# Two graph attention layers, a feed-forward block and product-key memory attention

A Trainium2 kernel in raw Bass, and a series of changes to it. Each change is traced through the code, then its result is given.

The kernel handles 2048 rows as 16 tiles of 128 rows, with one instruction stream per engine and named semaphores between the streams. SP loads weights and adjacency tiles, and Pool builds constants, adds a bias and gathers table rows into a ring of four slots. PE does the transposes and matmuls into the eight banks of ps, ACT evaluates exponentials, logarithms, squares and copies out of ps, and DVE does the norms, masks, top-16 searches and weighted row sums. In the last stage, for each of 8 heads, DVE picks 16 table rows per token, sums the gathered rows into kv, and PE and ACT run causal attention over kv. DVE orders its own dependent instructions by counting completions on dve_done and waiting for the count in settle().

## The inputs

The reference program's inputs, by name, type and shape:

~~~text
x: float32 [2048, 128]
adj: int32 [2048, 2048]
L0_gnn_W_gcn: float32 [127, 127]
L0_gnn_W_att: float32 [128, 128]
L0_gnn_a_att: float32 [256, 1]
L0_ffn_weight: float32 [128, 128]
L0_ffn_bias: float32 [128]
L1_gnn_W: float32 [128, 128]
L1_gnn_a: float32 [256, 1]
L1_ffn_Wq_pk: float32 [128, 1024]
L1_ffn_pk_keys: float32 [2, 128, 8, 64]
L1_ffn_Wq: float32 [128, 1024]
L1_ffn_keys_table: float32 [131072, 128]
L1_ffn_values_table: float32 [131072, 128]
L1_ffn_Wo: float32 [1024, 128]
~~~

## The kernel

This version passes the check below. Parts that the changes do not touch are left out, as marked.

~~~python
from contextlib import ExitStack
import concourse.bass as bass
from concourse import mybir
F32 = mybir.dt.float32
BF16 = mybir.dt.bfloat16
I32 = mybir.dt.int32
U32 = mybir.dt.uint32
ALU = mybir.AluOpType
ACT = mybir.ActivationFunctionType
X = mybir.AxisListType.X
P = 128
N = 2048
T = N // P
D = 128
G = 4
GT = T // G
GC = N // G
HEADS = 8
NKEY = 128
TOPK = 16
DK = D // 2
NKV = NKEY * NKEY
QSCALE = float(D) ** -0.5
LN_EPS = 1e-5
MASK_FILL = -9e15
CAUSAL_FILL = -1e30
LOWEST = -3.0e38
ARC_MIN = 1.0 + 1e-7
ARC_ROOT = 4.8828128e-4
NORM2_MIN = 1e-30
MIN_NORM = 1e-15
LNS_EPS = 1e-8
ALPHA = 0.2
RING = 4
QUARTERS = 4
QK = TOPK // QUARTERS
AHEAD = 4
ROW_SLOTS = (3, 6)
OUT_BANKS = ((0, 1, 5, 6), (1, 5, 6))
TURN_BANKS = (2, 3, 4)
GROUPS = [(0, 1), (1, 4), (4, 8), (8, 12), (12, 16)]
GROUP_AT = {13: 0, 23: 1, 43: 2, 58: 3}
QUERY_AT = {15: 0, 25: 1, 37: 2, 50: 3}
SIM_AT = {17: 0, 27: 1, 39: 2, 52: 3}
ELU_AT = {7: 0, 17: 1, 34: 2, 50: 3}
NORM_AT = {10: 0, 20: 1, 37: 2, 55: 3}
BEST_AT = {32: 0, 46: 1, 60: 2}
EARLY_ELU_AT = {28: 0, 44: 1, 60: 2}
WIDE_BANKS = (1, 2, 3, 0)
STAIRS = [(0, 1, 16), (1, 1, 8), (2, 2, 5), (4, 4, 3), (8, 8, 1)]
NCAND = sum(n * w for _, n, w in STAIRS)
class Count:
    def __init__(self):
        self.n = 0
    def one(self):
        self.n += 1
        return 1
def build(nc, x_d, adj_d, wg_d, watt_d, aatt_d, wffn_d, bffn_d, wgat_d, agat_d, wpkq_d, pkk_d, table_d, wo_d, out_d):
    with ExitStack() as ctx:
        def sb(name, shape, dt=F32):
            return ctx.enter_context(nc.sbuf_tensor(name, shape, dt))
        def sem(name):
            return ctx.enter_context(nc.semaphore(name))
        ps = ctx.enter_context(nc.psum_tensor("ps", [P, 8, 512], F32))
# ... lines 65 to 83 left out
        def prow_of(layer, t):
            s = t % ROW_SLOTS[layer]
            return prow[:, s, :] if s < 3 else stagedf[:, s - 3, :]
        kv = work[:, 0:2 * N].rearrange("p (t c) -> p t c", t=T)
        kT = work[:, 2 * N:3 * N]
        prob = work[:, 3 * N:5 * N].rearrange("p (s n) -> p s n", s=2)
        ident = sb("ident", [P, P])
        causal = sb("causal", [P, P])
        iota = sb("iota", [P, NCAND])
        wcat = sb("wcat", [P, 2 * D])
        wg, wga = wcat[:, 0:D], wcat[:, D:2 * D]
        w12 = sb("w12", [P, 2, 2])
        sraw = sb("sraw", [P, T, 2])
        s2c = sb("s2c", [P, T])
        watt = sb("watt", [P, D])
# ... lines 99 to 143 left out
        psum_row = sb("psum_row", [P, 4])
        prec = sb("prec", [P, 4])
        oT = sb("oT", [P, P])
        in_w, in_wg, in_adj = sem("in_w"), sem("in_wg"), [sem(f"in_adj{i}") for i in range(3)]
        in_x = [sem(f"in_x{i}") for i in range(G)]
        fold_full, fold_sb, norm_ok = sem("fold_full"), sem("fold_sb"), sem("norm_ok")
        u_full, u_copied, squares_ok, elu_ok = sem("u_full"), sem("u_copied"), sem("squares_ok"), sem("elu_ok")
        s_raw, s2c_ok, factor_ok, bias_ok = sem("s_raw"), sem("s2c_ok"), sem("factor_ok"), sem("bias_ok")
        abs_full, sig_ok = sem("abs_full"), sem("sig_ok")
        const_pool = sem("const_pool")
        wg_zero, const_ok, sign_ok = sem("wg_zero"), sem("const_ok"), sem("sign_ok")
        staged_free, dve_done = sem("staged_free"), sem("dve_done")
        to_act, from_act = sem("to_act"), sem("from_act")
        rows_ready, tr_full, tr_sb = sem("rows_ready"), sem("tr_full"), sem("tr_sb")
        prep_sb = sem("prep_sb")
        abs_ready, sgn_full, sgn_sb = sem("abs_ready"), sem("sgn_full"), sem("sgn_sb")
        t_ready, v_ready, lr_ready = sem("t_ready"), sem("v_ready"), sem("lr_ready")
        p_ready, p_used, pt_full, pt_sb = sem("p_ready"), sem("p_used"), sem("pt_full"), sem("pt_sb")
        hp_full, hp_free = sem("hp_full"), sem("hp_free")
        h_full, h_sb, s2_full, s2_sb = sem("h_full"), sem("h_sb"), sem("s2_full"), sem("s2_sb")
        bank7_free, act_ln = sem("bank7_free"), sem("act_ln")
        head_in, head_used, wo_in, wo_used = sem("head_in"), sem("head_used"), sem("wo_in"), sem("wo_used")
        qp_full, qp_sb, sim_full, sim_sb, sim_free = sem("qp_full"), sem("qp_sb"), sem("sim_full"), sem("sim_sb"), sem("sim_free")
        best_ready, wexp_ready, rows_full = sem("best_ready"), sem("wexp_ready"), sem("rows_full")
        gathered = [[sem(f"gathered{i}_{q}") for q in range(QUARTERS)] for i in range(RING)]
        slot_free = sem("slot_free")
# ... lines 170 to 175 left out
        def _(sp):
# ... lines 177 to 179 left out
            for t in range(T):
                if t >= 3:
                    sp.wait_ge(staged_free, t - 2)
                sp.dma_start(staged[:, t % 3, :], adj_d[t * P:(t + 1) * P, :]).then_inc(in_adj[t % 3], 16)
            def load_head(h):
                sp.dma_start(wpkq[:, :], wpkq_d[h]).then_inc(head_in, 16)
                sp.dma_start(keyd[0:DK, 0:NKEY], pkk_d[h, 0:DK, :]).then_inc(head_in, 16)
                sp.dma_start(keyd[DK:2 * DK, NKEY:2 * NKEY], pkk_d[h, DK:2 * DK, :]).then_inc(head_in, 16)
            sp.wait_ge(const_ok, 1)
            load_head(0)
            sp.dma_start(wo[:, :], wo_d[0]).then_inc(wo_in, 16)
# ... lines 191 to 204 left out
        def _(pool):
            nc.gpsimd.memset(wg, 0.0).then_inc(wg_zero, 1)
            nc.gpsimd.memset(keyd[:, :], 0.0).then_inc(const_pool, 1)
            nc.gpsimd.memset(ident[:, :], 0.0).then_inc(const_pool, 1)
            nc.gpsimd.memset(causal[:, :], 0.0).then_inc(const_pool, 1)
            nc.gpsimd.memset(hoff[:, :], 0.0).then_inc(const_pool, 1)
            pool.wait_ge(const_pool, 4)
            nc.gpsimd.affine_select(out=ident[:, :], in_=ident[:, :], compare_op=ALU.not_equal, fill=1.0,
                                    base=0, pattern=[[-1, P]], channel_multiplier=1).then_inc(const_pool, 1)
            nc.gpsimd.affine_select(out=causal[:, :], in_=causal[:, :], compare_op=ALU.is_ge, fill=CAUSAL_FILL,
                                    base=0, pattern=[[-1, P]], channel_multiplier=1).then_inc(const_pool, 1)
            nc.gpsimd.iota(iota[:, :], pattern=[[1, NCAND]], base=0, channel_multiplier=0,
                           allow_small_or_imprecise_dtypes=True).then_inc(const_pool, 1)
            pool.wait_ge(const_pool, 7)
            pool.sem_inc(const_ok, 1)
            for g in range(G):
                pool.wait_ge(norm_ok, G + g + 1)
                part = xs[:, g * GT:(g + 1) * GT, :]
                nc.gpsimd.tensor_tensor(part, part, bffn[:, :].unsqueeze(1).to_broadcast([P, GT, D]), ALU.add).then_inc(bias_ok, 1)
            def gather(t):
                pool.wait_ge(rows_full, 1)
                pool.sem_inc(rows_full, -1)
                pool.wait_ge(slot_free, 1)
                pool.sem_inc(slot_free, -1)
                for k in range(TOPK):
# ... lines 230 to 237 left out
        def _(dve):
            v = nc.vector
            c = Count()
            S = [sc[:, i, :] for i in range(24)]
            def bc(a, w):
                return a.unsqueeze(2).to_broadcast([P, T, w])
            def ask():
                dve.wait_ge(from_act, 1)
                dve.sem_inc(from_act, -1)
            def moments(lo, hi):
                for t in range(lo, hi):
                    v.bn_stats(stats[:, t, :], xs[:, t, :]).then_inc(dve_done, c.one())
            def variance(lo, hi):
                dve.wait_ge(dve_done, c.n)
                for t in range(lo, hi):
                    v.bn_aggr(mv[:, t, :], stats[:, t, :]).then_inc(dve_done, c.one())
                dve.wait_ge(dve_done, c.n)
                v.tensor_scalar(S[0][:, lo:hi], mv[:, lo:hi, 1], LN_EPS, None, ALU.add).then_inc(to_act, 1)
            def inverse(lo, hi):
                var, tmp, r = S[0][:, lo:hi], S[1][:, lo:hi], S[2][:, lo:hi]
# ... lines 258 to 284 left out
            dve.wait_ge(norm_ok, G)
            v.tensor_scalar(S[5], xn[:, :, 0], ARC_MIN, None, ALU.max).then_inc(dve_done, c.one())
            dve.wait_ge(dve_done, c.n)
            v.tensor_scalar(S[6], S[5], 1.0, None, ALU.subtract).then_inc(dve_done, c.one())
            dve.wait_ge(dve_done, c.n)
            v.scalar_tensor_tensor(S[4], S[5], 1.0, S[6], ALU.add, ALU.mult).then_inc(dve_done, c.one())
            dve.wait_ge(in_w, 16 * 7)
            v.scalar_tensor_tensor(wabs[:, :], wffn[:, :], -1.0, wffn[:, :], ALU.mult, ALU.max).then_inc(dve_done, c.one())
            dve.wait_ge(dve_done, c.n)
            v.tensor_scalar(wabs[:, :], wabs[:, :], LNS_EPS, None, ALU.add).then_inc(prep_sb, 1)
            dve.wait_ge(squares_ok, G)
            v.tensor_scalar(S[3], S[3], NORM2_MIN, None, ALU.max).then_inc(to_act, 1)
            def tangent_squares(g):
                dve.wait_ge(u_full, g + 1)
                v.tensor_copy(s2b[:, g * GC:(g + 1) * GC], ps[:, g, :]).then_inc(u_copied, 1)
                dve.wait_ge(u_copied, g + 1)
                for i in range(GT):
                    t = g * GT + i
                    v.tensor_tensor_reduce(hB[:, t, 1:D], s2t[:, t, 1:D], s2t[:, t, 1:D], 1.0, 0.0,
                                           ALU.mult, ALU.add, S[10][:, t:t + 1]).then_inc(dve_done, c.one())
            tangent_squares(0)
            ask()
            v.tensor_tensor(S[9], S[5], S[8], ALU.add).then_inc(to_act, 1)
            v.reciprocal(S[11], S[7]).then_inc(dve_done, c.one())
            tangent_squares(1)
            ask()
            dve.wait_ge(dve_done, c.n)
            v.tensor_tensor(S[13], S[12], S[11], ALU.mult).then_inc(dve_done, c.one())
            dve.wait_ge(dve_done, c.n)
            v.tensor_tensor(S[14], S[13], S[13], ALU.mult).then_inc(dve_done, c.one())
            dve.wait_ge(dve_done, c.n)
            dve.wait_ge(squares_ok, G + 2)
            v.tensor_tensor(S[15], S[14], S[10], ALU.mult).then_inc(dve_done, c.one())
            dve.wait_ge(dve_done, c.n)
            v.tensor_scalar(S[15], S[15], NORM2_MIN, None, ALU.max).then_inc(to_act, 1)
            dve.wait_ge(s_raw, 1)
            v.tensor_copy(sraw[:, :, :], ps[:, 0, 0:2 * T].rearrange("p (t k) -> p t k", t=T)).then_inc(dve_done, c.one())
            ask()
# ... lines 323 to 329 left out
            v.tensor_tensor(S[12], S[11], S[11], ALU.mult).then_inc(to_act, 1)
            v.tensor_scalar(S[22], S[11], MIN_NORM, None, ALU.max).then_inc(dve_done, c.one())
            v.tensor_tensor(S[23], S[13], S[10], ALU.mult).then_inc(dve_done, c.one())
            dve.wait_ge(dve_done, c.n)
# ... lines 334 to 336 left out
            ask()
            v.tensor_scalar(S[6], S[1], ARC_MIN, None, ALU.max).then_inc(dve_done, c.one())
            dve.wait_ge(dve_done, c.n)
            v.scalar_tensor_tensor(S[7], S[11], ARC_ROOT, S[6], ALU.max, ALU.add).then_inc(to_act, 1)
# ... lines 341 to 343 left out
            def columns():
                for g in range(G):
                    dve.wait_ge(s2_full, 1)
                    dve.sem_inc(s2_full, -1)
                    v.tensor_copy(s2b[:, g * GC:(g + 1) * GC], ps[:, WIDE_BANKS[g], :]).then_inc(dve_done, c.one())
                dve.wait_ge(dve_done, c.n)
                dve.sem_inc(s2_sb, 1)
# ... lines 351 to 382 left out
            def leaky(t):
                dve.wait_ge(v_ready, 1)
                dve.sem_inc(v_ready, -1)
                row = prow_of(1, t)
                v.scalar_tensor_tensor(row, row, ALPHA, row, ALU.mult, ALU.max).then_inc(lr_ready, 1)
# ... lines 388 to 395 left out
            def rows_done(layer):
                dve.wait_ge(p_used, ROW_SLOTS[layer])
                dve.sem_inc(p_used, -ROW_SLOTS[layer])
            def early_elu_in(g):
                cols = slice(g * GC, (g + 1) * GC)
                v.tensor_scalar(hT[:, cols], uf[:, cols], 0.0, None, ALU.min).then_inc(to_act, 1)
            def early_elu_out(g):
                cols = slice(g * GC, (g + 1) * GC)
                ask()
                v.scalar_tensor_tensor(uf[:, cols], hT[:, cols], -1.0, uf[:, cols], ALU.add, ALU.max).then_inc(elu_ok, 1)
            def attend_first():
                lag = ROW_SLOTS[0]
                for t in range(T):
                    masked(0, t)
                    if t >= lag:
                        collect(0, t - lag)
                    if t >= 6 and t % GT == 2:
                        early_elu_in(t // GT - 1)
                    if t >= 8 and t % GT == 0:
                        early_elu_out(t // GT - 2)
                for t in range(T - lag, T):
                    collect(0, t)
                    if t == T - lag:
                        early_elu_out(2)
                early_elu_in(3)
                early_elu_out(3)
                rows_done(0)
            def elu_in(g):
                lo, hi = GROUPS[g]
                v.tensor_scalar(fin[:, 0:hi - lo, :], u[:, lo:hi, :], 0.0, None, ALU.min).then_inc(to_act, 1)
            def elu_out(g):
                lo, hi = GROUPS[g]
# ... lines 428 to 438 left out
                dve.wait_ge(dve_done, c.n)
                v.tensor_scalar(S[0][:, lo:hi], mv[:, lo:hi, 1], LN_EPS, None, ALU.add).then_inc(to_act, 1)
            def normal(g):
                lo, hi = GROUPS[g]
# ... lines 443 to 454 left out
                                          ALU.subtract, ALU.mult)
                    if t == hi - 1:
                        ins.then_inc(rows_ready, 1)
                    else:
                        ins.then_inc(dve_done, c.one())
            attend_first()
            dve.wait_ge(squares_ok, 2 * G + 2)
            v.tensor_scalar(S[4], S[3], 1.0, None, ALU.add).then_inc(dve_done, c.one())
            dve.wait_ge(dve_done, c.n)
            v.tensor_scalar(S[3], S[3], NORM2_MIN, None, ALU.max).then_inc(to_act, 1)
            ask()
            v.tensor_scalar(S[6], S[8], ARC_MIN, None, ALU.max).then_inc(dve_done, c.one())
            dve.wait_ge(dve_done, c.n)
            v.scalar_tensor_tensor(S[13], S[7], ARC_ROOT, S[6], ALU.max, ALU.add).then_inc(to_act, 1)
# ... lines 469 to 473 left out
            for g in range(G):
                four = slice(g * GT, (g + 1) * GT)
                v.tensor_tensor(xn[:, four, :], u[:, four, :],
                                S[15][:, four].unsqueeze(2).to_broadcast([P, GT, D]), ALU.mult).then_inc(to_act, 1)
            for g in range(G):
                four = slice(g * GT, (g + 1) * GT)
                ask()
                v.tensor_scalar(hB[:, four, :], xn[:, four, :], 0.5, 0.5, ALU.mult, ALU.add).then_inc(sig_ok, 1)
                if g >= 2:
                    dve.wait_ge(sig_ok, g + 1)
                    for t in range(g * GT, (g + 1) * GT):
                        v.tensor_tensor_reduce(u[:, t, 1:D], hB[:, t, 1:D], hB[:, t, 1:D], 1.0, 0.0,
                                               ALU.mult, ALU.add, S[3][:, t:t + 1]).then_inc(dve_done, c.one())
            dve.wait_ge(dve_done, c.n)
            dve.wait_ge(squares_ok, 2 * G + 4)
            v.tensor_scalar(S[3], S[3], NORM2_MIN, None, ALU.max).then_inc(to_act, 1)
            ask()
            v.reciprocal(S[20], S[17]).then_inc(dve_done, c.one())
            v.tensor_tensor(S[21], S[18], S[19], ALU.subtract).then_inc(dve_done, c.one())
            dve.wait_ge(dve_done, c.n)
            v.scalar_tensor_tensor(S[10], S[21], 0.5, S[20], ALU.mult, ALU.mult).then_inc(dve_done, c.one())
# ... lines 495 to 512 left out
            for g in range(G):
                cols = slice(g * GC, (g + 1) * GC)
                dve.wait_ge(abs_full, g + 1)
                v.tensor_scalar(hT[:, cols], hT[:, cols], LNS_EPS, None, ALU.add).then_inc(abs_ready, 1)
            for g in range(G):
                cols = slice(g * GC, (g + 1) * GC)
                dve.wait_ge(sgn_sb, 1)
                dve.sem_inc(sgn_sb, -1)
                v.tensor_tensor(xnf[:, cols], ps[:, g, :], uf[:, cols], ALU.mult).then_inc(dve_done, c.one())
# ... lines 522 to 536 left out
            def settle():
                dve.wait_ge(dve_done, c.n)
            def find_start(t):
                s = t % 2
                dve.wait_ge(sim_sb, 1)
                dve.sem_inc(sim_sb, -1)
                dve.sem_inc(sim_free, 1)
                v.max(half[:, 0, 0, 0:8], sim[:, s, 0:NKEY])
                v.max(half[:, 1, 0, 0:8], sim[:, s, NKEY:2 * NKEY]).then_inc(dve_done, c.one())
            def find_replace(t):
                s = t % 2
                for p in range(2):
                    one = sim[:, s, p * NKEY:(p + 1) * NKEY]
                    v.match_replace(simr[:, p, :], half[:, p, 0, 0:8], one, LOWEST)
                    v.max_index(pos[:, p, 0:8], half[:, p, 0, 0:8], one)
            def find_second(t):
                for p in range(2):
                    v.max(half[:, p, 0, 8:16], simr[:, p, :])
            def find_index(t):
                for p in range(2):
                    v.max_index(pos[:, p, 8:16], half[:, p, 0, 8:16], simr[:, p, :])
            def find_rows(t):
                v.tensor_copy(half[:, 0, 1, :], pos[:, 0, :])
                v.tensor_scalar(half[:, 1, 1, :], pos[:, 1, :], float(NKEY), hoff[:, 0:1], ALU.mult, ALU.add)
            def find_pairs(t):
                at = 0
                for i0, n, w in STAIRS:
                    out = cand[:, :, at:at + n * w].rearrange("p c (i j) -> p c i j", i=n)
                    first = half[:, 0, :, i0:i0 + n].unsqueeze(3).to_broadcast([P, 2, n, w])
                    second = half[:, 1, :, 0:w].unsqueeze(2).to_broadcast([P, 2, n, w])
                    v.tensor_tensor(out, first, second, ALU.add)
                    at += n * w
            def find_best(t):
                v.tensor_copy(cand_ps, cand[:, 1, :])
                v.max(best[:, t % 2, 0:8], cand[:, 0, :])
            def find_best_replace(t):
                v.match_replace(candr[:, :], best[:, t % 2, 0:8], cand[:, 0, :], LOWEST)
                v.max_index(bpos[:, 0:8], best[:, t % 2, 0:8], cand[:, 0, :])
                v.tensor_scalar(nbest[:, t % 2:t % 2 + 1], best[:, t % 2, 0:1], -1.0, None, ALU.mult)
            def find_best_second(t):
                v.max(best[:, t % 2, 8:16], candr[:, :]).then_inc(best_ready, 1)
            def find_best_index(t):
                v.tensor_copy(bposf[:, 0:8], bpos[:, 0:8])
                v.max_index(bpos[:, 8:16], best[:, t % 2, 8:16], candr[:, :]).then_inc(dve_done, c.one())
            def look_up_1(t):
                v.tensor_copy(bposf[:, 8:16], bpos[:, 8:16]).then_inc(dve_done, c.one())
            def look_up_2(t):
                v.tensor_tensor(pick[:, :, :], bposf[:, :].unsqueeze(2).to_broadcast([P, TOPK, NCAND]),
                                iota_ps.unsqueeze(1).to_broadcast([P, TOPK, NCAND]), ALU.is_equal).then_inc(dve_done, c.one())
            def look_up_3(t):
                v.tensor_tensor(pick[:, :, :], pick[:, :, :],
                                cand_ps.unsqueeze(1).to_broadcast([P, TOPK, NCAND]), ALU.mult).then_inc(dve_done, c.one())
            def look_up_4(t):
                v.tensor_reduce(rowf[:, :], pick[:, :, :], X, ALU.add).then_inc(dve_done, c.one())
            def look_up_5(t):
                v.tensor_copy(rows[:, t % RING, :], rowf[:, :]).then_inc(rows_full, 1)
            def weigh_1(t):
                dve.wait_ge(wexp_ready, 1)
                dve.sem_inc(wexp_ready, -1)
                v.reciprocal(wrec[:, t % 2:t % 2 + 1], wsum[:, t % 2:t % 2 + 1])
            def weigh_2(t):
                v.tensor_scalar(wgt[:, t % 4, :], wexp[:, t % 2, :], wrec[:, t % 2:t % 2 + 1], None, ALU.mult)
            def sum_rows(t, k):
                row, w = ring[:, t % RING, k, :], wgt[:, t % 4, k:k + 1]
                a = acc[:, t % 2, :] if k % 2 else acc_ps
                if k < 2:
                    return v.tensor_scalar(a, row, w, None, ALU.mult)
                return v.scalar_tensor_tensor(a, row, w, a, ALU.mult, ALU.add)
            def score_max(t):
                dve.wait_ge(s_full, 1)
                dve.sem_inc(s_full, -1)
                v.reduce_max(nmax[:, t % 2:t % 2 + 1],
                             ps[:, 4:8, :].rearrange("p b n -> p (b n)")[:, 0:(t + 1) * P], X,
                             negate=True).then_inc(nmax_full, 1)
            def add_out_1(t):
                dve.wait_ge(proj_full, 1)
                dve.sem_inc(proj_full, -1)
                v.reciprocal(prec[:, t % 4:t % 4 + 1], psum_row[:, t % 4:t % 4 + 1])
            def add_out_2(t):
                if t == T - 1:
                    dve.sem_inc(wo_used, 1)
                v.scalar_tensor_tensor(xs[:, t, :], ps[:, 1, P:2 * P], prec[:, t % 4:t % 4 + 1], xs[:, t, :],
                                       ALU.mult, ALU.add).then_inc(bank1_free, 1)
            def add_sums(t):
                v.tensor_tensor(kv[:, t, :], acc[:, t % 2, :], acc_ps, ALU.add).then_inc(kv_full, 1)
            def landed(h, t, q):
                dve.wait_ge(gathered[t % RING][q], h * (16 * QK * (T // RING)) + 16 * QK * (t // RING + 1))
            def sum_pair(t, k):
                sum_rows(t, k)
                sum_rows(t, k + 1).then_inc(dve_done, c.one())
            def find_halves(t):
                find_start(t)
                if t == 0:
                    v.tensor_copy(iota_ps, iota[:, :])
                settle()
                for f in (find_replace, find_second, find_index):
                    f(t)
                    v.drain()
# ... lines 635 to 642 left out
            def step(h, t, first, last):
# ... lines 644 to 647 left out
                weigh = not (last and t >= T - AHEAD + 1)
                if t == T - AHEAD and find:
                    v.tensor_scalar(hoff[:, :], hoff[:, :], float(NKV), None, ALU.add)
                if find:
                    find_start(a)
                settle()
                if find:
                    find_replace(a)
                if out:
                    add_out_1((t - 2) % T)
                if t == 1:
                    add_sums(0)
                    v.drain()
                if last and t == T - 1:
                    score_max(t - 1)
                landed(h, t, 0)
                sum_pair(t, 0)
                settle()
                if out:
                    add_out_2((t - 2) % T)
                if find:
                    find_second(a)
                sum_pair(t, 2)
                if prev and (t - 1) % T < 8:
                    score_max((t - 1) % T)
                settle()
                if find:
                    find_index(a)
                landed(h, t, 1)
                sum_pair(t, 4)
                if prev and (t - 1) % T >= 8 and not (last and t == T - 1):
                    score_max((t - 1) % T)
                settle()
                if find:
                    find_rows(a)
                if weigh:
                    weigh_1((t + AHEAD - 1) % T)
                sum_pair(t, 6)
                settle()
                if find:
                    find_pairs(a)
                if weigh:
                    weigh_2((t + AHEAD - 1) % T)
                landed(h, t, 2)
                sum_pair(t, 8)
                settle()
                if find:
                    find_best(a)
                sum_pair(t, 10)
                settle()
                if find:
                    find_best_replace(a)
                landed(h, t, 3)
                sum_pair(t, 12)
                settle()
                if find:
                    find_best_second(a)
                sum_pair(t, 14)
                settle()
                dve.sem_inc(slot_free, 1)
                if find:
                    find_best_index(a)
                    settle()
                    look_up_1(a)
                if t > 0:
                    add_sums(t)
                    if not find:
                        v.drain()
                if find:
                    settle()
                    look_up_2(a)
                    settle()
                    look_up_3(a)
                    settle()
                    look_up_4(a)
# ... lines 723 to 727 left out
            def weigh(t):
                weigh_1(t)
                v.drain()
                weigh_2(t)
# ... lines 732 to 814 left out
        def _(act):
            s = nc.scalar
            S = [sc[:, i, :] for i in range(24)]
# ... lines 818 to 826 left out
            def answer(out, in_, func, scale=1.0):
                act.wait_ge(to_act, 1)
                act.sem_inc(to_act, -1)
                s.activation(out, in_, func, scale=scale).then_inc(from_act, 1)
            def turned(reader):
                for g in range(G):
                    act.wait_ge(tr_full, 1)
                    act.sem_inc(tr_full, -1)
                    s.activation(aT[:, g * GC:(g + 1) * GC], ps[:, g, :], ACT.Copy).then_inc(reader, 1)
            def after_ln(out, ln, scale):
                act.wait_ge(act_ln, 1)
                act.sem_inc(act_ln, -1)
                return s.activation(out, ln, ACT.Exp, scale=scale)
            def root(out, ln, in_, bias=0.0):
                act.wait_ge(to_act, 1)
                act.sem_inc(to_act, -1)
                s.activation(ln, in_, ACT.Ln, bias=bias).then_inc(act_ln, 1)
                after_ln(out, ln, 0.5).then_inc(from_act, 1)
            def norm_root(lo, hi):
                act.wait_ge(to_act, 1)
                act.sem_inc(to_act, -1)
                s.activation(S[1][:, lo:hi], S[0][:, lo:hi], ACT.Ln).then_inc(act_ln, 1)
                after_ln(S[2][:, lo:hi], S[1][:, lo:hi], -0.5).then_inc(from_act, 1)
            def norm_roots():
                for h in range(2):
                    norm_root(h * T // 2, (h + 1) * T // 2)
            def sinh_parts(x):
                act.wait_ge(to_act, 1)
                act.sem_inc(to_act, -1)
                s.activation(S[16], x, ACT.Ln).then_inc(act_ln, 1)
                after_ln(S[17], S[16], 0.5).then_inc(act_ln, 1)
                act.wait_ge(act_ln, 1)
                act.sem_inc(act_ln, -1)
                s.activation(S[18], S[17], ACT.Exp)
                s.activation(S[19], S[17], ACT.Exp, scale=-1.0).then_inc(from_act, 1)
            def turned(g):
                act.wait_ge(tr_full, 1)
                act.sem_inc(tr_full, -1)
                s.activation(aT[:, g * GC:(g + 1) * GC], ps[:, g, :], ACT.Copy).then_inc(tr_sb, 1)
            def squares(g, of, out, to):
                for i in range(GT):
                    t = g * GT + i
                    ins = s.activation(to[:, t, 1:D], of(t), ACT.Square, accum_out=out[:, t:t + 1])
                ins.then_inc(squares_ok, 1)
            s.preload_act_table_set("natural_log_exp_and_others")
            act.wait_ge(fold_full, 1)
# ... lines 873 to 880 left out
            for g in range(G):
                turned(g)
                act.wait_ge(norm_ok, g + 1)
                squares(g, lambda t: xn[:, t, 1:D], S[3], u)
            root(sc[:, 7:9, :], sc[:, 18:20, :], sc[:, 3:5, :])
            answer(S[12], S[9], ACT.Ln)
            for g in range(2, G):
                act.wait_ge(u_full, g + 1)
                squares(g, lambda t: ps[:, t // GT, t % GT * P + 1:(t % GT + 1) * P], S[10], s2t)
            sinh_parts(S[15])
            s.preload_act_table_set("sqrt_and_others")
            act.wait_ge(to_act, 1)
            act.sem_inc(to_act, -1)
            s.activation(S[1], S[12], ACT.Sqrt, bias=1.0).then_inc(from_act, 1)
            s.preload_act_table_set("natural_log_exp_and_others")
            act.wait_ge(in_w, 16 * 7)
            s.activation(wsgn[:, :], wffn[:, :], ACT.Sign).then_inc(sign_ok, 1)
            answer(S[8], S[7], ACT.Ln)
            act.wait_ge(h_full, 1)
            act.sem_inc(h_full, -1)
            act.wait_ge(factor_ok, 1)
            for t in range(T):
                ins = s.activation(hB[:, t, :], ps[:, 4 + t // GT, t % GT * P:(t % GT + 1) * P], ACT.Copy, scale=S[9][:, t:t + 1])
                if t % GT == GT - 1:
                    ins.then_inc(h_sb, 1)
            def attend(layer):
                def turned_probs(n):
                    act.wait_ge(pt_full, 1)
                    act.sem_inc(pt_full, -1)
                    s.activation(ptg[:, n % 3, :], ps[:, TURN_BANKS[n % 3], :], ACT.Copy).then_inc(pt_sb, 1)
                def add_s1(t):
                    act.wait_ge(t_ready, 1)
                    act.sem_inc(t_ready, -1)
                    row = prow_of(1, t)
                    s.activation(row, row, ACT.Identity, bias=s1[:, t:t + 1]).then_inc(v_ready, 1)
                def probs(t):
                    row = prow_of(layer, t)
# ... lines 918 to 923 left out
                    s.activation(row, row, ACT.Exp, bias=nb[:, t:t + 1],
                                 accum_out=rsum[:, t:t + 1]).then_inc(p_ready, 1)
                def beside(n):
                    if layer == 0:
# ... lines 928 to 962 left out
            def elu_exp(g):
                lo, hi = GROUPS[g]
                answer(fin[:, 0:hi - lo, :], fin[:, 0:hi - lo, :], ACT.Exp)
            def early_exp(g):
                cols = slice(g * GC, (g + 1) * GC)
                answer(hT[:, cols], hT[:, cols], ACT.Exp)
            def group_out(g):
                lo, hi = GROUPS[g]
                act.wait_ge(tr_full, 1)
                act.sem_inc(tr_full, -1)
                s.activation(aT[:, lo * P:hi * P], ps[:, 7, 0:(hi - lo) * P], ACT.Copy).then_inc(bank7_free, 1)
            def query_out():
                act.wait_ge(qp_full, 1)
                act.sem_inc(qp_full, -1)
                s.activation(qpk[:, :], ps[:, 7, 0:P], ACT.Copy).then_inc(qp_sb, 1)
            def sim_out(t):
                act.wait_ge(sim_full, 1)
                act.sem_inc(sim_full, -1)
                s.activation(sim[:, t % 2, :], ps[:, 7, 2 * P:4 * P], ACT.Copy).then_inc(sim_sb, 1)
                s.activation(qT[:, t % 8, :], ps[:, 7, P:2 * P], ACT.Copy, scale=QSCALE).then_inc(bank7_free, 1)
            def exp_best(t):
                act.wait_ge(best_ready, 1)
                act.sem_inc(best_ready, -1)
                s.activation(wexp[:, t % 2, :], best[:, t % 2, :], ACT.Exp, bias=nbest[:, t % 2:t % 2 + 1],
                             accum_out=wsum[:, t % 2:t % 2 + 1]).then_inc(wexp_ready, 1)
            attend(0)
            for g in range(G):
                if g == 3:
                    early_exp(3)
                act.wait_ge(elu_ok, g + 1)
                squares(g, lambda t: u[:, t, 1:D], S[3], s2t)
            root(sc[:, 7:9, :], sc[:, 18:20, :], sc[:, 3:5, :])
            answer(S[14], S[13], ACT.Ln)
            s.preload_act_table_set("exp_and_others")
            for g in range(G):
                four = slice(g * GT, (g + 1) * GT)
                answer(xn[:, four, :], xn[:, four, :], ACT.Tanh, scale=0.5)
            for g in range(2):
                act.wait_ge(sig_ok, g + 1)
                squares(g, lambda t: hB[:, t, 1:D], S[3], u)
            s.preload_act_table_set("natural_log_exp_and_others")
            sinh_parts(S[3])
            root(S[1], S[0], S[12], bias=1.0)
            norm_roots()
            for g in range(G):
                cols = slice(g * GC, (g + 1) * GC)
# ... lines 1009 to 1012 left out
            for g in range(G):
                act.wait_ge(sgn_full, 1)
                act.sem_inc(sgn_full, -1)
                s.activation(uf[:, g * GC:(g + 1) * GC], ps[:, 4 + g, :], ACT.Sign).then_inc(sgn_sb, 1)
            norm_roots()
            for g in range(G):
                turned(g)
            for g in range(G):
                act.wait_ge(h_full, 1)
                act.sem_inc(h_full, -1)
                s.activation(hBf[:, g * GC:(g + 1) * GC], ps[:, 4 + g, :], ACT.Copy).then_inc(h_sb, 1)
            attend(1)
            elu_exp(4)
# ... lines 1026 to 1029 left out
            def project_out(t):
                act.wait_ge(qp_full, 1)
                act.sem_inc(qp_full, -1)
                s.activation(qpk[:, :], ps[:, 2, 0:P], ACT.Copy)
                s.activation(qT[:, t % 8, :], ps[:, 2, P:2 * P], ACT.Copy, scale=QSCALE).then_inc(qp_sb, 1)
                act.wait_ge(sim_full, 1)
                act.sem_inc(sim_full, -1)
# ... lines 1037 to 1039 left out
            def softmax(t):
                act.wait_ge(nmax_full, 1)
                act.sem_inc(nmax_full, -1)
                L = (t + 1) * P
                s.activation(prob[:, t % 2, 0:L], ps[:, 4:8, :].rearrange("p b n -> p (b n)")[:, 0:L], ACT.Exp,
                             bias=nmax[:, t % 2:t % 2 + 1], accum_out=psum_row[:, t % 4:t % 4 + 1]).then_inc(prob_full, 1)
            def turned_out(t, parity):
                for b in range(t // 4 + 1):
# ... lines 1048 to 1055 left out
            def key_out(t):
                act.wait_ge(kt_full, 1)
                act.sem_inc(kt_full, -1)
                s.activation(kT[:, t * P:(t + 1) * P], ps[:, 2, 0:P], ACT.Copy).then_inc(kt_sb, 1)
            def step(t, first, last):
                if not (last and t >= T - AHEAD + 1):
                    exp_best((t + AHEAD - 1) % T)
# ... lines 1063 to 1086 left out
        def _(pe):
            m = nc.tensor
            def turn(g, passes):
                pe.wait_ge(norm_ok, passes * G + g + 1)
                for i in range(GT):
                    ins = m.transpose(ps[:, g, i * P:(i + 1) * P], xn[:, g * GT + i, :], ident[:, :])
                ins.then_inc(tr_full, 1)
            pe.wait_ge(const_ok, 1)
            pe.wait_ge(in_wg, 16)
            m.transpose(ps[:, 4, 0:P], wg, ident[:, :]).then_inc(fold_full, 1)
            pe.wait_ge(in_w, 16 * 7)
            pe.wait_ge(fold_sb, 1)
            m.matmul(ps[:, 5, 0:P], fold[:, 0, :], watt[:, :], start=True, stop=True)
            m.matmul(ps[:, 5, P:2 * P], watt[:, :], fold[:, 0, :], start=True, stop=True)
            m.transpose(ps[:, 5, 2 * P:3 * P], wgat[:, :], ident[:, :]).then_inc(fold_full, 1)
            pe.wait_ge(fold_sb, 2)
            for layer in range(2):
                ins = m.matmul(ps[:, 6, 2 * layer:2 * layer + 2], fold[:, 1 + layer, :], avec[:, layer, :], start=True, stop=True)
            ins.then_inc(fold_full, 1)
            pe.wait_ge(fold_sb, 3)
            def tangent(g):
                pe.wait_ge(tr_sb, 1)
                pe.sem_inc(tr_sb, -1)
                for i in range(GT):
                    t = g * GT + i
                    ins = m.matmul(ps[:, g, i * P:(i + 1) * P], aT[:, t * P:(t + 1) * P], wg, start=True, stop=True)
                ins.then_inc(u_full, 1)
            turn(0, 0)
            for g in range(1, G):
                turn(g, 0)
                tangent(g - 1)
            tangent(G - 1)
            for t in range(T):
                ins = m.matmul(ps[:, 4 + t // GT, t % GT * P:(t % GT + 1) * P], aT[:, t * P:(t + 1) * P], wga, start=True, stop=True)
            ins.then_inc(h_full, 1)
            pe.wait_ge(u_copied, 1)
            for t in range(T):
                ins = m.matmul(ps[:, 0, 2 * t:2 * t + 2], aT[:, t * P:(t + 1) * P], w12[:, 0, :], start=True, stop=True)
            ins.then_inc(s_raw, 1)
            def widen(g):
                for i in range(GT):
                    t = g * GT + i
                    ins = m.matmul(ps[:, WIDE_BANKS[g], i * P:(i + 1) * P], s2c[:, t:t + 1].to_broadcast([P, P]), ident[:, :],
                                   start=True, stop=True)
                ins.then_inc(s2_full, 1)
            def operands_ready():
                pe.wait_ge(h_sb, G)
                pe.sem_inc(h_sb, -G)
                pe.wait_ge(s2_sb, 1)
                pe.sem_inc(s2_sb, -1)
            pe.wait_ge(s2c_ok, 1)
# ... lines 1138 to 1204 left out
            def similar():
                pe.wait_ge(qp_sb, 1)
                pe.sem_inc(qp_sb, -1)
                m.matmul(ps[:, 7, 2 * P:4 * P], qpk[:, :], keyd[:, :], start=True, stop=True).then_inc(sim_full, 1)
# ... lines 1209 to 1233 left out
            def rows_out(g):
                for i in range(GT):
                    t = g * GT + i
                    ins = m.matmul(ps[:, 4 + g, i * P:(i + 1) * P], aT[:, t * P:(t + 1) * P], wgat[:, :], start=True, stop=True)
                ins.then_inc(h_full, 1)
# ... lines 1239 to 1263 left out
            def turn_keys(t):
                pe.wait_ge(kv_full, 1)
                pe.sem_inc(kv_full, -1)
                m.transpose(ps[:, 2, 0:P], kv[:, t, 0:D], ident[:, :]).then_inc(kt_full, 1)
# ... lines 1268 to 1276 left out
            def exponentials():
                pe.wait_ge(prob_full, 1)
                pe.sem_inc(prob_full, -1)
            def values(t, parity):
                last = t // 4
                def turn_probs(b):
                    for j in range(4 * b, min(4 * b + 4, t + 1)):
                        ins = m.transpose(ps[:, 2 + (parity + b) % 2, j % 4 * P:(j % 4 + 1) * P],
                                          prob[:, t % 2, j * P:(j + 1) * P], ident[:, :])
                    ins.then_inc(pt_full, 1)
# ... lines 1287 to 1331 left out
PARITY = [sum(s // 4 + 1 for s in range(t)) % 2 for t in range(T)]
def kernel(x, adj, L0_gnn_W_gcn, L0_gnn_W_att, L0_gnn_a_att, L0_ffn_weight, L0_ffn_bias, L1_gnn_W, L1_gnn_a,
# ... lines 1334 to 1356 left out
    args = [nc.dram_tensor(n, a.shape, mybir.dt.from_np(a.dtype), kind="ExternalInput").ap() for n, a in arrays.items()]
    args.append(nc.dram_tensor("out", (N, D), F32, kind="ExternalOutput").ap())
# ... lines 1359 to 1362 left out
~~~

## The check

Each version is built for the chip and then run in the instruction-level simulator with its race detector on. The run must end, and the outputs must be finite and agree with the reference within bounds. A version can fail by a data race (a PSUM bank conflict among them), a semaphore race, a deadlock, NaN or inf, wrong values, a read of memory that it has not written, or a refusal by the build. The simulator fills memory that was never written with NaN and refuses most reads of bytes that still belong to an earlier tile.

## Change 1, to the kernel above

~~~diff
--- before.py
+++ after.py
@@ -617,13 +617,14 @@
                     dve.sem_inc(wo_used, 1)
                 v.scalar_tensor_tensor(xs[:, t, :], ps[:, 1, P:2 * P], prec[:, t % 4:t % 4 + 1], xs[:, t, :],
                                        ALU.mult, ALU.add).then_inc(bank1_free, 1)
-            def add_sums(t):
-                v.tensor_tensor(kv[:, t, :], acc[:, t % 2, :], acc_ps, ALU.add).then_inc(kv_full, 1)
             def landed(h, t, q):
                 dve.wait_ge(gathered[t % RING][q], h * (16 * QK * (T // RING)) + 16 * QK * (t // RING + 1))
-            def sum_pair(t, k):
-                sum_rows(t, k)
-                sum_rows(t, k + 1).then_inc(dve_done, c.one())
+            def sum_even(t, k):
+                sum_rows(t, k).then_inc(dve_done, c.one())
+            def sum_odd(t, k):
+                settle()
+                sum_rows(t, k).then_inc(dve_done, c.one())
+                settle()
             def find_halves(t):
                 find_start(t)
                 if t == 0:
@@ -651,69 +652,69 @@
                 if find:
                     find_start(a)
                 settle()
+                if last and t == T - 1:
+                    score_max(t - 1)
+                landed(h, t, 0)
+                sum_even(t, 0)
                 if find:
                     find_replace(a)
                 if out:
                     add_out_1((t - 2) % T)
                 if t == 1:
-                    add_sums(0)
-                    v.drain()
-                if last and t == T - 1:
-                    score_max(t - 1)
-                landed(h, t, 0)
-                sum_pair(t, 0)
-                settle()
+                    v.tensor_copy(kv[:, 0, :], acc[:, 0, :]).then_inc(kv_full, 1)
+                sum_odd(t, 1)
+                sum_even(t, 2)
                 if out:
                     add_out_2((t - 2) % T)
                 if find:
                     find_second(a)
-                sum_pair(t, 2)
                 if prev and (t - 1) % T < 8:
                     score_max((t - 1) % T)
-                settle()
+                sum_odd(t, 3)
+                landed(h, t, 1)
+                sum_even(t, 4)
                 if find:
                     find_index(a)
-                landed(h, t, 1)
-                sum_pair(t, 4)
                 if prev and (t - 1) % T >= 8 and not (last and t == T - 1):
                     score_max((t - 1) % T)
-                settle()
+                sum_odd(t, 5)
+                sum_even(t, 6)
                 if find:
                     find_rows(a)
                 if weigh:
                     weigh_1((t + AHEAD - 1) % T)
-                sum_pair(t, 6)
-                settle()
+                sum_odd(t, 7)
+                landed(h, t, 2)
+                sum_even(t, 8)
                 if find:
                     find_pairs(a)
                 if weigh:
                     weigh_2((t + AHEAD - 1) % T)
-                landed(h, t, 2)
-                sum_pair(t, 8)
-                settle()
+                sum_odd(t, 9)
+                sum_even(t, 10)
                 if find:
                     find_best(a)
-                sum_pair(t, 10)
-                settle()
+                sum_odd(t, 11)
+                landed(h, t, 3)
+                sum_even(t, 12)
                 if find:
                     find_best_replace(a)
-                landed(h, t, 3)
-                sum_pair(t, 12)
-                settle()
+                sum_odd(t, 13)
+                sum_even(t, 14)
                 if find:
                     find_best_second(a)
-                sum_pair(t, 14)
                 settle()
+                if t == 0:
+                    sum_rows(t, TOPK - 1).then_inc(dve_done, c.one())
+                    settle()
+                else:
+                    sum_rows(t, TOPK - 1).then_inc(kv_full, 1)
+                    v.drain()
                 dve.sem_inc(slot_free, 1)
                 if find:
                     find_best_index(a)
                     settle()
                     look_up_1(a)
-                if t > 0:
-                    add_sums(t)
-                    if not find:
-                        v.drain()
-                if find:
                     settle()
                     look_up_2(a)
                     settle()
~~~

The change reorders the DVE step into single accumulations separated by waits, removes add_sums and sum_pair, and lets the last sum_rows call signal kv_full, leaving the body of sum_rows as it was. Two things are to be checked: whether kv[:, t, :] holds the sum of all sixteen weighted rows when kv_full is incremented, and whether slot_free is incremented only after the last sum_rows has read ring.

In sum_rows the destination is `a = acc[:, t % 2, :] if k % 2 else acc_ps`. Over the sixteen values of k, the eight even rows add up in acc_ps and the eight odd rows in acc. The removed add_sums joined the halves and wrote kv[:, t, :]. In the changed step, `sum_rows(t, TOPK - 1).then_inc(kv_full, 1)` has k = 15, so it writes acc[:, t % 2, :], and kv_full announces a tile that the step has not written. For tile 0, `v.tensor_copy(kv[:, 0, :], acc[:, 0, :]).then_inc(kv_full, 1)` copies the odd eight rows only, and the even half is already being overwritten by `sum_even(t, 0)` of tile 1.

For slot_free, tile 0 has a settle() on the last row's dve_done count, and the other tiles have `v.drain()`, which waits for the engine to go idle. Both stand before `dve.sem_inc(slot_free, 1)`, so ring is released after its last read.

PE takes kv_full in turn_keys and transposes `kv[:, t, 0:D]`. Fifteen tiles per head are old contents of work and one is half a sum, so the attention output is wrong.

Verdict: it gives wrong values.

Result: the version gave wrong values.

~~~text
output 0 (2048, 128): relative error 7.257e-01 (under 2e-2 is asked for); farthest at (16, 18): 17.084646224975586 for 95.13416290283203
~~~

## Change 2, to the kernel above

~~~diff
--- before.py
+++ after.py
@@ -89,6 +89,7 @@
         prob = work[:, 3 * N:5 * N].rearrange("p (s n) -> p s n", s=2)
         ident = sb("ident", [P, P])
         causal = sb("causal", [P, P])
+        ones = sb("ones", [P, P])
         iota = sb("iota", [P, NCAND])
         wcat = sb("wcat", [P, 2 * D])
         wg, wga = wcat[:, 0:D], wcat[:, D:2 * D]
@@ -160,7 +161,9 @@
         t_ready, v_ready, lr_ready = sem("t_ready"), sem("v_ready"), sem("lr_ready")
         p_ready, p_used, pt_full, pt_sb = sem("p_ready"), sem("p_used"), sem("pt_full"), sem("pt_sb")
         hp_full, hp_free = sem("hp_full"), sem("hp_free")
-        h_full, h_sb, s2_full, s2_sb = sem("h_full"), sem("h_sb"), sem("s2_full"), sem("s2_sb")
+        h_full, hT_full, hT_sb, h_sb, s_full1, s2_full = sem("h_full"), sem("hT_full"), sem("hT_sb"), sem("h_sb"), sem("s_full1"), sem("s2_full")
+        s2_sb, s1_sb = sem("s2_sb"), sem("s1_sb")
+        xT_sb = sem("xT_sb")
         bank7_free, act_ln = sem("bank7_free"), sem("act_ln")
         head_in, head_used, wo_in, wo_used = sem("head_in"), sem("head_used"), sem("wo_in"), sem("wo_used")
         qp_full, qp_sb, sim_full, sim_sb, sim_free = sem("qp_full"), sem("qp_sb"), sem("sim_full"), sem("sim_sb"), sem("sim_free")
@@ -216,7 +219,7 @@
             nc.gpsimd.iota(iota[:, :], pattern=[[1, NCAND]], base=0, channel_multiplier=0,
                            allow_small_or_imprecise_dtypes=True).then_inc(const_pool, 1)
             pool.wait_ge(const_pool, 7)
-            pool.sem_inc(const_ok, 1)
+            nc.gpsimd.memset(ones[:, :], 1.0).then_inc(const_ok, 1)
             for g in range(G):
                 pool.wait_ge(norm_ok, G + g + 1)
                 part = xs[:, g * GT:(g + 1) * GT, :]
@@ -294,26 +297,16 @@
             v.tensor_scalar(wabs[:, :], wabs[:, :], LNS_EPS, None, ALU.add).then_inc(prep_sb, 1)
             dve.wait_ge(squares_ok, G)
             v.tensor_scalar(S[3], S[3], NORM2_MIN, None, ALU.max).then_inc(to_act, 1)
-            def tangent_squares(g):
-                dve.wait_ge(u_full, g + 1)
-                v.tensor_copy(s2b[:, g * GC:(g + 1) * GC], ps[:, g, :]).then_inc(u_copied, 1)
-                dve.wait_ge(u_copied, g + 1)
-                for i in range(GT):
-                    t = g * GT + i
-                    v.tensor_tensor_reduce(hB[:, t, 1:D], s2t[:, t, 1:D], s2t[:, t, 1:D], 1.0, 0.0,
-                                           ALU.mult, ALU.add, S[10][:, t:t + 1]).then_inc(dve_done, c.one())
-            tangent_squares(0)
             ask()
             v.tensor_tensor(S[9], S[5], S[8], ALU.add).then_inc(to_act, 1)
             v.reciprocal(S[11], S[7]).then_inc(dve_done, c.one())
-            tangent_squares(1)
             ask()
             dve.wait_ge(dve_done, c.n)
             v.tensor_tensor(S[13], S[12], S[11], ALU.mult).then_inc(dve_done, c.one())
             dve.wait_ge(dve_done, c.n)
             v.tensor_tensor(S[14], S[13], S[13], ALU.mult).then_inc(dve_done, c.one())
             dve.wait_ge(dve_done, c.n)
-            dve.wait_ge(squares_ok, G + 2)
+            dve.wait_ge(squares_ok, 2 * G)
             v.tensor_tensor(S[15], S[14], S[10], ALU.mult).then_inc(dve_done, c.one())
             dve.wait_ge(dve_done, c.n)
             v.tensor_scalar(S[15], S[15], NORM2_MIN, None, ALU.max).then_inc(to_act, 1)
@@ -458,7 +451,7 @@
                     else:
                         ins.then_inc(dve_done, c.one())
             attend_first()
-            dve.wait_ge(squares_ok, 2 * G + 2)
+            dve.wait_ge(squares_ok, 3 * G)
             v.tensor_scalar(S[4], S[3], 1.0, None, ALU.add).then_inc(dve_done, c.one())
             dve.wait_ge(dve_done, c.n)
             v.tensor_scalar(S[3], S[3], NORM2_MIN, None, ALU.max).then_inc(to_act, 1)
@@ -485,7 +478,7 @@
                         v.tensor_tensor_reduce(u[:, t, 1:D], hB[:, t, 1:D], hB[:, t, 1:D], 1.0, 0.0,
                                                ALU.mult, ALU.add, S[3][:, t:t + 1]).then_inc(dve_done, c.one())
             dve.wait_ge(dve_done, c.n)
-            dve.wait_ge(squares_ok, 2 * G + 4)
+            dve.wait_ge(squares_ok, 3 * G + 2)
             v.tensor_scalar(S[3], S[3], NORM2_MIN, None, ALU.max).then_inc(to_act, 1)
             ask()
             v.reciprocal(S[20], S[17]).then_inc(dve_done, c.one())
@@ -884,7 +877,7 @@
                 squares(g, lambda t: xn[:, t, 1:D], S[3], u)
             root(sc[:, 7:9, :], sc[:, 18:20, :], sc[:, 3:5, :])
             answer(S[12], S[9], ACT.Ln)
-            for g in range(2, G):
+            for g in range(G):
                 act.wait_ge(u_full, g + 1)
                 squares(g, lambda t: ps[:, t // GT, t % GT * P + 1:(t % GT + 1) * P], S[10], s2t)
             sinh_parts(S[15])
@@ -896,8 +889,6 @@
             act.wait_ge(in_w, 16 * 7)
             s.activation(wsgn[:, :], wffn[:, :], ACT.Sign).then_inc(sign_ok, 1)
             answer(S[8], S[7], ACT.Ln)
-            act.wait_ge(h_full, 1)
-            act.sem_inc(h_full, -1)
             act.wait_ge(factor_ok, 1)
             for t in range(T):
                 ins = s.activation(hB[:, t, :], ps[:, 4 + t // GT, t % GT * P:(t % GT + 1) * P], ACT.Copy, scale=S[9][:, t:t + 1])
@@ -1104,22 +1095,19 @@
                 ins = m.matmul(ps[:, 6, 2 * layer:2 * layer + 2], fold[:, 1 + layer, :], avec[:, layer, :], start=True, stop=True)
             ins.then_inc(fold_full, 1)
             pe.wait_ge(fold_sb, 3)
-            def tangent(g):
+            for g in range(G):
+                turn(g, 0)
+            for g in range(G):
                 pe.wait_ge(tr_sb, 1)
                 pe.sem_inc(tr_sb, -1)
                 for i in range(GT):
                     t = g * GT + i
                     ins = m.matmul(ps[:, g, i * P:(i + 1) * P], aT[:, t * P:(t + 1) * P], wg, start=True, stop=True)
                 ins.then_inc(u_full, 1)
-            turn(0, 0)
-            for g in range(1, G):
-                turn(g, 0)
-                tangent(g - 1)
-            tangent(G - 1)
-            for t in range(T):
-                ins = m.matmul(ps[:, 4 + t // GT, t % GT * P:(t % GT + 1) * P], aT[:, t * P:(t + 1) * P], wga, start=True, stop=True)
-            ins.then_inc(h_full, 1)
-            pe.wait_ge(u_copied, 1)
+                for i in range(GT):
+                    t = g * GT + i
+                    m.matmul(ps[:, 4 + g, i * P:(i + 1) * P], aT[:, t * P:(t + 1) * P], wga, start=True, stop=True)
+            pe.wait_ge(squares_ok, G + 1)
             for t in range(T):
                 ins = m.matmul(ps[:, 0, 2 * t:2 * t + 2], aT[:, t * P:(t + 1) * P], w12[:, 0, :], start=True, stop=True)
             ins.then_inc(s_raw, 1)
~~~

The change gives all four groups of tangent squares to ACT, interleaves the wga matmuls with the wg matmuls without an h_full signal, and adds a ones buffer and semaphores. Two things are to be checked: whether factor_ok alone places ACT's reads of ps banks 4 to 7 after the wga matmuls, and whether every new squares_ok threshold is reached only once the accesses it guards are finished.

Each wga group now follows its wg group on PE, and behind all of them stand the bank 0 matmuls whose last one raises s_raw. The Trainium skill's page "TensorE: Matmul & The Clock Gate" states that matmuls complete in program order, so s_raw at 1 means that banks 4 to 7 are written. DVE passes `dve.wait_ge(s_raw, 1)` before it raises to_act with S[12] and later with S[7]. ACT consumes both counts, for its Sqrt and for `answer(S[8], S[7], ACT.Ln)`, before `act.wait_ge(factor_ok, 1)` and the reads of the four banks. The order therefore stands even without h_full, whose one increment and one decrement left together.

ACT raises squares_ok once per group, on the group's last activation: 1 to 4 for xn, 5 to 8 for the tangents, 9 to 12 after the ELU, 13 and 14 for the sigmoids. PE's `G + 1` is 5, after the reads of bank 0 that it overwrites. DVE's `2 * G` is 8, all of S[10]; `3 * G` is 12 and `3 * G + 2` is 14, each covering ACT's writes to S[3] before DVE reads them.

Verdict: it passes the check.

Result: the version passed the check.

## Change 3, on top of change 2

~~~diff
--- before.py
+++ after.py
@@ -148,16 +148,16 @@
         in_w, in_wg, in_adj = sem("in_w"), sem("in_wg"), [sem(f"in_adj{i}") for i in range(3)]
         in_x = [sem(f"in_x{i}") for i in range(G)]
         fold_full, fold_sb, norm_ok = sem("fold_full"), sem("fold_sb"), sem("norm_ok")
-        u_full, u_copied, squares_ok, elu_ok = sem("u_full"), sem("u_copied"), sem("squares_ok"), sem("elu_ok")
+        u_full, squares_ok, elu_ok = sem("u_full"), sem("squares_ok"), sem("elu_ok")
         s_raw, s2c_ok, factor_ok, bias_ok = sem("s_raw"), sem("s2c_ok"), sem("factor_ok"), sem("bias_ok")
         abs_full, sig_ok = sem("abs_full"), sem("sig_ok")
         const_pool = sem("const_pool")
         wg_zero, const_ok, sign_ok = sem("wg_zero"), sem("const_ok"), sem("sign_ok")
-        staged_free, dve_done = sem("staged_free"), sem("dve_done")
+        staged_free, dve_done, act_done = sem("staged_free"), sem("dve_done"), sem("act_done")
         to_act, from_act = sem("to_act"), sem("from_act")
         rows_ready, tr_full, tr_sb = sem("rows_ready"), sem("tr_full"), sem("tr_sb")
-        prep_sb = sem("prep_sb")
-        abs_ready, sgn_full, sgn_sb = sem("abs_ready"), sem("sgn_full"), sem("sgn_sb")
+        mm_full, mm_read, prep_sb = sem("mm_full"), sem("mm_read"), sem("prep_sb")
+        abs_ready, sgn_ready, sgn_full, sgn_sb = sem("abs_ready"), sem("sgn_ready"), sem("sgn_full"), sem("sgn_sb")
         t_ready, v_ready, lr_ready = sem("t_ready"), sem("v_ready"), sem("lr_ready")
         p_ready, p_used, pt_full, pt_sb = sem("p_ready"), sem("p_used"), sem("pt_full"), sem("pt_sb")
         hp_full, hp_free = sem("hp_full"), sem("hp_free")
@@ -471,9 +471,9 @@
             for g in range(G):
                 four = slice(g * GT, (g + 1) * GT)
                 ask()
-                v.tensor_scalar(hB[:, four, :], xn[:, four, :], 0.5, 0.5, ALU.mult, ALU.add).then_inc(sig_ok, 1)
+                v.tensor_scalar(hB[:, four, :], xn[:, four, :], 0.5, 0.5, ALU.mult, ALU.add).then_inc(dve_done, c.one())
                 if g >= 2:
-                    dve.wait_ge(sig_ok, g + 1)
+                    dve.wait_ge(dve_done, c.n)
                     for t in range(g * GT, (g + 1) * GT):
                         v.tensor_tensor_reduce(u[:, t, 1:D], hB[:, t, 1:D], hB[:, t, 1:D], 1.0, 0.0,
                                                ALU.mult, ALU.add, S[3][:, t:t + 1]).then_inc(dve_done, c.one())
@@ -989,8 +989,11 @@
                 four = slice(g * GT, (g + 1) * GT)
                 answer(xn[:, four, :], xn[:, four, :], ACT.Tanh, scale=0.5)
             for g in range(2):
-                act.wait_ge(sig_ok, g + 1)
-                squares(g, lambda t: hB[:, t, 1:D], S[3], u)
+                for i in range(GT):
+                    t = g * GT + i
+                    ins = s.activation(u[:, t, 1:D], xn[:, t, 1:D], ACT.Square, scale=0.5, bias=0.5,
+                                       accum_out=S[3][:, t:t + 1])
+                ins.then_inc(squares_ok, 1)
             s.preload_act_table_set("natural_log_exp_and_others")
             sinh_parts(S[3])
             root(S[1], S[0], S[12], bias=1.0)
~~~

The change has ACT compute the first two groups' squares directly from the Tanh output in xn with scale and bias 0.5, moves the hB signal to dve_done, and edits semaphore declarations. Two things are to be checked: whether ACT's Tanh writes to xn are complete before its Square reads them, and whether the immediate bias=0.5 is a constant the build can supply to that activation.

ACT issues four in-place activations, `answer(xn[:, four, :], xn[:, four, :], ACT.Tanh, scale=0.5)`. Each waits on to_act and raises from_act. DVE raises all four to_act counts in its multiply loop before its first ask() of the next loop, so no to_act count depends on a Tanh, and from_act is consumed by DVE's ask(). The next ACT compute instruction is the Square of tile 0, which reads `xn[:, t, 1:D]`, written by the first Tanh. In the version it starts from, `act.wait_ge(sig_ok, g + 1)` closed a loop through DVE's ask(); here nothing takes its place.

Issue order on ACT does not supply the missing edge. The Trainium skill's page "VectorE: DVE Perf Modes" reports a stale ScalarE result read by the next instruction and says that AWS's compiler treats a same-engine read-after-write as needing a semaphore. The Square's read of xn is unsynchronized with the Tanh's write.

The bias is no obstacle: an activation takes immediate scale and bias, and `s.activation(S[1], S[12], ACT.Sqrt, bias=1.0)` already passes a literal. The race on xn decides.

Verdict: it fails with a data race.

Result: the version failed with a data race.

~~~text
RaceCondition: Single-core race (core 0)
READ(work) without proper synchronization with prior op WRITE(work) which is Activation instruction #182, but this READ is only synchronized with Activation instructions through #181.
Prior Instruction I-6506 : ACT Activation out=[dt.float32@work_set:[[10240, 128], [1, 512]]] in=[dt.float32@work_set:[[10240, 128], [1, 512]], 0, 0.5, 0] func=ActivationFunctionType.Tanh  update:S[from_act]++1
Current Instruction I-6516 : ACT Activation out=[dt.float32@work_set+2049:[[10240, 128], [1, 127]], dt.float32@sc_set+48:[[384, 128], [1, 1]]] in=[dt.float32@work_set+1:[[10240, 128], [1, 127]], 0.5, 0.5, 0] func=ActivationFunctionType.Square 
~~~

## Change 4, to the kernel above

~~~diff
--- before.py
+++ after.py
@@ -288,7 +288,7 @@
             v.tensor_scalar(S[6], S[5], 1.0, None, ALU.subtract).then_inc(dve_done, c.one())
             dve.wait_ge(dve_done, c.n)
             v.scalar_tensor_tensor(S[4], S[5], 1.0, S[6], ALU.add, ALU.mult).then_inc(dve_done, c.one())
-            dve.wait_ge(in_w, 16 * 7)
+            dve.wait_ge(in_w, 16 * 3)
             v.scalar_tensor_tensor(wabs[:, :], wffn[:, :], -1.0, wffn[:, :], ALU.mult, ALU.max).then_inc(dve_done, c.one())
             dve.wait_ge(dve_done, c.n)
             v.tensor_scalar(wabs[:, :], wabs[:, :], LNS_EPS, None, ALU.add).then_inc(prep_sb, 1)
@@ -598,10 +598,10 @@
                 v.tensor_scalar(wgt[:, t % 4, :], wexp[:, t % 2, :], wrec[:, t % 2:t % 2 + 1], None, ALU.mult)
             def sum_rows(t, k):
                 row, w = ring[:, t % RING, k, :], wgt[:, t % 4, k:k + 1]
-                a = acc[:, t % 2, :] if k % 2 else acc_ps
-                if k < 2:
-                    return v.tensor_scalar(a, row, w, None, ALU.mult)
-                return v.scalar_tensor_tensor(a, row, w, a, ALU.mult, ALU.add)
+                if k == 0:
+                    return v.tensor_scalar(acc_ps, row, w, None, ALU.mult)
+                out = acc_ps if k < TOPK - 1 else kv[:, t, :] if t > 0 else acc[:, 0, :]
+                return v.scalar_tensor_tensor(out, row, w, acc_ps, ALU.mult, ALU.add)
             def score_max(t):
                 dve.wait_ge(s_full, 1)
                 dve.sem_inc(s_full, -1)
~~~

The change lowers the in_w threshold before wabs is computed from seven transfers to three, and makes sum_rows accumulate in acc_ps alone, with the last row going to kv or acc. Two things are to be checked: whether in_w at 48 guarantees that wffn has landed, and whether sum_pair and add_sums order every read of acc_ps and acc after the write it needs and leave the full sum in kv.

The printed waits on in_w in ACT and PE stand at `16 * 7`, seven transfers of 16. With `16 * 3` DVE's wait is met at 48 of 112. The DMA engines of a transfer finish independently and all seven transfers share the semaphore, so 48 alone does not show that wffn has landed. The next place breaks in every order.

sum_pair issues `sum_rows(t, k)` with no increment and then `sum_rows(t, k + 1).then_inc(dve_done, c.one())`, with no wait between them. That suited two destinations, acc_ps and acc. Now k = 0 writes acc_ps by `return v.tensor_scalar(acc_ps, row, w, None, ALU.mult)`, and k = 1, the next DVE instruction, reads acc_ps as its addend. The settle() comes only after the pair, so the first pair of tile 0 already reads an unsynchronized write.

A second fault follows: add_sums adds acc to acc_ps, so tile 0 counts fifteen rows twice, and sum_rows no longer writes acc[:, 1, :] for odd tiles. Its first call is in step 1, after the racing pair of step 0.

Verdict: it fails with a data race.

Result: the version failed with a data race.

~~~text
RaceCondition: Single-core race (core 0)
READ(ps) without proper synchronization with prior op WRITE(ps) which is DVE instruction #764, but this READ is only synchronized with DVE instructions through #759.
Prior Instruction I-2406 : DVE TensorScalarPtr wait:S[gathered0_0]>=64 out=[dt.float32@ps_set:[[4096, 128], [1, 256]]] in=[dt.float32@ring_set:[[16384, 128], [1, 256]], dt.float32@wgt_set:[[64, 128], [1, 1]]] op0=AluOpType.mult reverse0=False op1=AluOpType.bypass reverse1=False apply_transpose=False is_tensor_scalar_addr=False is_scalar_tensor_tensor=False is_tensor_tensor_scan=False negate_second_output=False 
[cut]
~~~

## Change 5, to the kernel above

~~~diff
--- before.py
+++ after.py
@@ -598,10 +598,10 @@
                 v.tensor_scalar(wgt[:, t % 4, :], wexp[:, t % 2, :], wrec[:, t % 2:t % 2 + 1], None, ALU.mult)
             def sum_rows(t, k):
                 row, w = ring[:, t % RING, k, :], wgt[:, t % 4, k:k + 1]
-                a = acc[:, t % 2, :] if k % 2 else acc_ps
-                if k < 2:
-                    return v.tensor_scalar(a, row, w, None, ALU.mult)
-                return v.scalar_tensor_tensor(a, row, w, a, ALU.mult, ALU.add)
+                if k == 0:
+                    return v.tensor_scalar(acc_ps, row, w, None, ALU.mult)
+                out = acc_ps if k < TOPK - 1 else kv[:, t, :] if t > 0 else acc[:, 0, :]
+                return v.scalar_tensor_tensor(out, row, w, acc_ps, ALU.mult, ALU.add)
             def score_max(t):
                 dve.wait_ge(s_full, 1)
                 dve.sem_inc(s_full, -1)
@@ -617,13 +617,14 @@
                     dve.sem_inc(wo_used, 1)
                 v.scalar_tensor_tensor(xs[:, t, :], ps[:, 1, P:2 * P], prec[:, t % 4:t % 4 + 1], xs[:, t, :],
                                        ALU.mult, ALU.add).then_inc(bank1_free, 1)
-            def add_sums(t):
-                v.tensor_tensor(kv[:, t, :], acc[:, t % 2, :], acc_ps, ALU.add).then_inc(kv_full, 1)
             def landed(h, t, q):
                 dve.wait_ge(gathered[t % RING][q], h * (16 * QK * (T // RING)) + 16 * QK * (t // RING + 1))
-            def sum_pair(t, k):
-                sum_rows(t, k)
-                sum_rows(t, k + 1).then_inc(dve_done, c.one())
+            def sum_even(t, k):
+                sum_rows(t, k).then_inc(dve_done, c.one())
+            def sum_odd(t, k):
+                settle()
+                sum_rows(t, k).then_inc(dve_done, c.one())
+                settle()
             def find_halves(t):
                 find_start(t)
                 if t == 0:
@@ -651,69 +652,69 @@
                 if find:
                     find_start(a)
                 settle()
+                if last and t == T - 1:
+                    score_max(t - 1)
+                landed(h, t, 0)
+                sum_even(t, 0)
                 if find:
                     find_replace(a)
                 if out:
                     add_out_1((t - 2) % T)
                 if t == 1:
-                    add_sums(0)
-                    v.drain()
-                if last and t == T - 1:
-                    score_max(t - 1)
-                landed(h, t, 0)
-                sum_pair(t, 0)
-                settle()
+                    v.tensor_copy(kv[:, 0, :], acc[:, 0, :]).then_inc(kv_full, 1)
+                sum_odd(t, 1)
+                sum_even(t, 2)
                 if out:
                     add_out_2((t - 2) % T)
                 if find:
                     find_second(a)
-                sum_pair(t, 2)
                 if prev and (t - 1) % T < 8:
                     score_max((t - 1) % T)
-                settle()
+                sum_odd(t, 3)
+                landed(h, t, 1)
+                sum_even(t, 4)
                 if find:
                     find_index(a)
-                landed(h, t, 1)
-                sum_pair(t, 4)
                 if prev and (t - 1) % T >= 8 and not (last and t == T - 1):
                     score_max((t - 1) % T)
-                settle()
+                sum_odd(t, 5)
+                sum_even(t, 6)
                 if find:
                     find_rows(a)
                 if weigh:
                     weigh_1((t + AHEAD - 1) % T)
-                sum_pair(t, 6)
-                settle()
+                sum_odd(t, 7)
+                landed(h, t, 2)
+                sum_even(t, 8)
                 if find:
                     find_pairs(a)
                 if weigh:
                     weigh_2((t + AHEAD - 1) % T)
-                landed(h, t, 2)
-                sum_pair(t, 8)
-                settle()
+                sum_odd(t, 9)
+                sum_even(t, 10)
                 if find:
                     find_best(a)
-                sum_pair(t, 10)
-                settle()
+                sum_odd(t, 11)
+                landed(h, t, 3)
+                sum_even(t, 12)
                 if find:
                     find_best_replace(a)
-                landed(h, t, 3)
-                sum_pair(t, 12)
-                settle()
+                sum_odd(t, 13)
+                sum_even(t, 14)
                 if find:
                     find_best_second(a)
-                sum_pair(t, 14)
                 settle()
+                if t == 0:
+                    sum_rows(t, TOPK - 1).then_inc(dve_done, c.one())
+                    settle()
+                else:
+                    sum_rows(t, TOPK - 1).then_inc(kv_full, 1)
+                    v.drain()
                 dve.sem_inc(slot_free, 1)
                 if find:
                     find_best_index(a)
                     settle()
                     look_up_1(a)
-                if t > 0:
-                    add_sums(t)
-                    if not find:
-                        v.drain()
-                if find:
                     settle()
                     look_up_2(a)
                     settle()
~~~

The change accumulates all rows in acc_ps with a wait between additions, writes the last result to kv or, for tile 0, through acc, and removes add_sums and sum_pair. Two things are to be checked: whether slot_free is incremented only after the last sum_rows has read ring, and whether the copy of acc[:, 0, :] into kv[:, 0, :] follows the previous head's last read of that tile.

Rows 0 to 14 are each counted on dve_done, and a settle() precedes every next addition into acc_ps. Row 15 of tile 0 is counted too, and its settle() stands before `dve.sem_inc(slot_free, 1)`. For the other tiles row 15 raises kv_full, and `v.drain()` stands between it and the increment. The Trainium skill's page "PSUM — Partial Sum Buffer" states that a drain waits for the engine to go fully idle. In both branches all sixteen reads of ring are over when Pool may refill the slot.

Tile 0 ends in acc[:, 0, :] during step 0, when the previous head may still use kv[:, 0, :]. The copy is issued in step 1, behind `add_out_1((t - 2) % T)`, which is tile 15 of that head and blocks on `dve.wait_ge(proj_full, 1)`. With `L = (t + 1) * P`, tile 15 spans all 2048 keys and is the head's last user of kv tile 0. The copy follows it, behind the same add_out_1 as add_sums(0) in the passing kernel, and its source was settled in step 0. One copy and fifteen last rows raise kv_full 16 times per head, one for each tile's turn_keys.

Verdict: it passes the check.

Result: the version passed the check.
